# A change to a kernel

A Trainium2 kernel in raw Bass. Each change is traced through the code before it is run; then its result is given, and at the end why.

## The inputs

The reference program's inputs, by name, type and shape:

~~~text
x: float32 [2, 1024, 256]
ctx_1024: float32 [2, 77, 256]
fside_1x16xSxS2_0: float32 [1, 16, 1024, 77]
mask_BxS2_bk0: bool [2, 77]
g_xattn: float32 [4]
g_ffn: float32 [4]
L0_xattn_Wq: float32 [256, 256]
L0_xattn_bq: float32 [256]
L0_xattn_Wk: float32 [256, 256]
L0_xattn_bk: float32 [256]
L0_xattn_Wv: float32 [256, 256]
L0_xattn_bv: float32 [256]
L0_xattn_Wp: float32 [256, 256]
L0_xattn_bp: float32 [256]
L0_ffn_W_fc: float32 [1024, 256]
L0_ffn_b_fc: float32 [1024]
L0_ffn_A_fc: float32 [16, 256]
L0_ffn_B_fc: float32 [1024, 16]
L0_ffn_W_proj: float32 [256, 1024]
L0_ffn_b_proj: float32 [256]
L0_ffn_A_proj: float32 [16, 1024]
L0_ffn_B_proj: float32 [256, 16]
L1_xattn_W_a: float32 [256, 256]
L1_xattn_W_p: float32 [100, 256]
L1_xattn_V_p: float32 [1, 100]
L1_ffn_ln_g: float32 [256]
L1_ffn_ln_b: float32 [256]
L1_ffn_w_qkv_l: float32 [256, 1536]
L1_ffn_w_out_l: float32 [512, 256]
L1_ffn_null_q: float32 [256]
L1_ffn_rt_q: float32 [1, 256]
L1_ffn_rt_kv: float32 [1, 256]
L1_ffn_rms_g: float32 [256]
L1_ffn_w_q_h: float32 [256, 512]
L1_ffn_w_kv_h: float32 [256, 8, 128]
L1_ffn_null_kv: float32 [2, 8, 64]
L1_ffn_w_out_h: float32 [512, 256]
L2_xattn_w_sim: float32 [768]
L2_xattn_b_sim: float32 [1]
L2_xattn_W_qv: float32 [1024, 256]
L2_xattn_b_qv: float32 [256]
L2_ffn_wf: float32 [256, 256]
L2_ffn_uf: float32 [256, 256]
L2_ffn_bf: float32 [256]
L2_ffn_wi: float32 [256, 256]
L2_ffn_ui: float32 [256, 256]
L2_ffn_bi: float32 [256]
L2_ffn_wc: float32 [256, 256]
L2_ffn_uc: float32 [256, 256]
L2_ffn_bc: float32 [256]
L2_ffn_wo: float32 [256, 256]
L2_ffn_uo: float32 [256, 256]
L2_ffn_bo: float32 [256]
L2_ffn_in_c: float32 [256]
L3_xattn_q_w: float32 [256, 256]
L3_xattn_q_b: float32 [256]
L3_xattn_k_w: float32 [256, 256]
L3_xattn_k_b: float32 [256]
L3_xattn_v_w: float32 [256, 256]
L3_xattn_v_b: float32 [256]
L3_xattn_o_w: float32 [256, 256]
L3_xattn_o_b: float32 [256]
L3_ffn_gate_w: float32 [16, 256]
L3_ffn_w1: float32 [16, 256, 128]
L3_ffn_w3: float32 [16, 256, 128]
L3_ffn_w2: float32 [16, 128, 256]
~~~

## The kernel

This version passes the check below. Parts that the changes do not touch are left out, as marked.

~~~python
from contextlib import ExitStack
import numpy as np
import concourse.bass as bass
from concourse import mybir
F32 = mybir.dt.float32
BF16 = mybir.dt.bfloat16
U8 = mybir.dt.uint8
I32 = mybir.dt.int32
ALU = mybir.AluOpType
ACT = mybir.ActivationFunctionType
AX = mybir.AxisListType
P = 128
B, S, D = 2, 1024, 256
NT = B * S // P
HT = S // P
DC = D // P
# ... lines 17 to 21 left out
SK = {"A": SC + 1, "G": SC}
# ... lines 23 to 27 left out
HDH = H8 * DH
WINDOW = 64
HC = HDH // P
NQ, NKV = 256, 512
FETCH, SEQ_CAP = 9.0 / 8.0, 2048
NE, TOP, INTER = 16, 4, 128
# ... lines 34 to 52 left out
def columns(pack):
    at, out = 0, {}
# ... lines 55 to 60 left out
        self.eng, self.sem, self.base, self.k, self.i, self.per = eng, sem, 0, 0, None, 0
# ... lines 62 to 111 left out
def done(layer, name):
    total = 0
    for each, count in TOTALS[name].items():
        if each == layer:
            return total
        total += count
def build(nc, ins, out):
    ctx = ExitStack()
    with ctx:
        def sb(name, shape, dt=F32):
            return ctx.enter_context(nc.sbuf_tensor(name, shape, dt))
        sems = {}
        def sem(name):
            if name not in sems:
                sems[name] = ctx.enter_context(nc.semaphore(name))
            return sems[name]
# ... lines 128 to 131 left out
        mean = sb("mean", [P, NT, 1])
# ... lines 133 to 164 left out
        ps = ctx.enter_context(nc.psum_tensor("ps", [P, 8, 512], F32))
        ident = pk["const"]["ident"]
# ... lines 167 to 189 left out
        SHIFT_AT = 162
# ... lines 191 to 203 left out
        S_TILES, HPT = 4, 2
# ... lines 205 to 216 left out
        def s_psum(u):
            at = u % 2 * HPT * SC
# ... lines 219 to 251 left out
        def heads16_pe(pe, L):
# ... lines 253 to 270 left out
            def spread_values(part):
# ... lines 272 to 275 left out
                for k in range(NVB // 2):
                    r, g = VBLOCKS[part * NVB // 2 + k]
                    for j in range(2):
                        h = 2 * g + j
                        at = SHIFT_AT + r * P - h * SK[L]
# ... lines 281 to 284 left out
            def turn_x(n):
                if n == 1:
                    pe.wait_ge(s("xT_ready"), 1 + done(L, "xT_ready"))
                if n >= 2:
                    pe.wait_ge(s("pT_ready"), 2 * (2 * n - 4) + 1 + done(L, "pT_ready"))
                for b in range(B):
                    pe.wait_ge(s("xn_ready"), nth(n, B, b) + done(L, "xn_ready"))
                    for c in range(DC):
                        mm = nc.tensor.transpose(ps[:, XT_BANK, c * D + b * P:c * D + (b + 1) * P],
                                                 A["xn"][:, b, c * P:(c + 1) * P], ident)
                mm.then_inc(s("xT_ps"), 1)
            def queries(n, co):
                pe.wait_ge(s("xT_ready"), nth(n, 1, 0) + done(L, "xT_ready"))
# ... lines 298 to 307 left out
            def scores(g):
# ... lines 309 to 319 left out
                for c in range(DC):
                    at = c * HPT * SC
# ... lines 322 to 328 left out
            def turn_p(k, xs):
# ... lines 330 to 334 left out
                pe.wait_ge(s("xT_ready"), xs + done(L, "xT_ready"))
# ... lines 336 to 415 left out
        def heads16_act(act, L):
# ... lines 417 to 422 left out
            def normed(n):
                for b in range(B):
                    t = n + b * HT
                    nc.scalar.activation(A["xn"][:, b, :], x[:, t, :], ACT.Identity, bias=A["nm"][:, t, :],
                                         scale=rstd[:, t, :]).then_inc(s("xn_ready"), 1)
            def take_x(n):
                act.wait_ge(s("xT_ps"), nth(n, 1, 0) + done(L, "xT_ps"))
                nc.scalar.copy(A["xnT"], ps[:, XT_BANK, :].rearrange("p (c n) -> p c n", c=DC)).then_inc(s("xT_ready"), 1)
# ... lines 431 to 562 left out
        def heads16_dve(dve, L):
# ... lines 564 to 569 left out
            def normed(n):
                for b in range(B):
                    t = n + b * HT
                    ve.tensor_scalar(A["xn"][:, b, :], x[:, t, :], mean[:, t, :], rstd[:, t, :],
                                     ALU.subtract, ALU.mult).then_inc(s("xn_ready"), 1)
# ... lines 575 to 624 left out
            dve.wait_ge(s("xT_ps"), 1 + done(L, "xT_ps"))
# ... lines 626 to 633 left out
            for g in range(NG16 + 2):
# ... lines 635 to 645 left out
                if L == "A" and g == 1:
                    dve.wait_ge(s("xT_ps"), 2 + done(L, "xT_ps"))
# ... lines 648 to 670 left out
        def norm_var_dve(dve, tiles):
# ... lines 672 to 674 left out
            mean_, rstd_ = (by_batch(v[:, :, 0])[:, :, tiles] for v in (mean, rstd))
# ... lines 676 to 693 left out
        BW = carve([("xn", (B, D)), ("xnT", (DC, B * P)), ("hT", (FC, B * P)), ("tmp", (B, D))])
# ... lines 695 to 701 left out
        QCOLS = 512
        ABSMAX_ROW, ABSMAX_ALL = ps[0:2, 0, 320:320 + P], ps[:, 0, 320:322]
        def ffn_quant_pool(pool, q):
            gp, link = nc.gpsimd, chain_pool.link
            j, step = divmod(q, 4)
            k, at = j // 4, j % 4 * QCOLS
            w, d = pk["B"][("fc", "proj")[k]][:, at:at + QCOLS], quant[:, at:at + QCOLS]
# ... lines 709 to 743 left out
        def ffn_pe(pe):
            w, lo = pk["B"], pk["lora"]
# ... lines 746 to 748 left out
            for j in range(4):
                mm = nc.tensor.matmul(ps[:, j, :], lo["afc"][band[j], :], lo["bfcT"][band[j], :], start=True, stop=True)
            mm.then_inc(sem("B_lora"), 1)
            for k in range(2):
                for j in range(4):
                    mm = nc.tensor.matmul(ps[:, 4 + j, k * D:(k + 1) * D], lo["aproj"][band[j], k * P:(k + 1) * P],
                                          lo["bprojT"][band[j], :], start=True, stop=True)
            mm.then_inc(sem("B_lora"), 1)
            pe.wait_ge(sem("B_weights"), 1)
            def turn_x(n):
                for b in range(B):
                    pe.wait_ge(sem("xn_ready"), nth(n, B, b) + done("B", "xn_ready"))
                    for c in range(DC):
                        mm = nc.tensor.transpose(ps[:, 0, c * D + b * P:c * D + (b + 1) * P],
                                                 BW["xn"][:, b, c * P:(c + 1) * P], ident)
                mm.then_inc(sem("xT_ps"), 1)
            def pair(n, more, first=False):
                pe.wait_ge(sem("xT_ready"), nth(n, 1, 0) + done("B", "xT_ready"))
                for f in range(FC):
                    if first and f == FC - 2:
                        pe.wait_ge(sem("B_weights"), 2)
                    for c in range(DC):
                        mm = nc.tensor.matmul(ps[:, 1 + f // 2, f % 2 * D:(f % 2 + 1) * D],
                                              w["fc"][:, c * F0 + f * P:c * F0 + (f + 1) * P], BW["xnT"][:, c, :],
# ... lines 773 to 775 left out
                if more:
                    turn_x(n + 1)
# ... lines 778 to 784 left out
                    mm.then_inc(sem("y_ps"), 1)
            turn_x(0)
# ... lines 787 to 790 left out
        def ffn_act(act):
            def take_x(n):
                act.wait_ge(sem("xT_ps"), nth(n, 1, 0) + done("B", "xT_ps"))
                nc.scalar.copy(BW["xnT"], ps[:, 0, :].rearrange("p (c n) -> p c n", c=DC)).then_inc(sem("xT_ready"), 1)
            def pair(n, more):
# ... lines 796 to 799 left out
                if more:
                    take_x(n + 1)
            take_x(0)
# ... lines 803 to 805 left out
        def ffn_dve(dve):
            def normed(n):
                for b in range(B):
                    t = n + b * HT
                    nc.vector.tensor_scalar(BW["xn"][:, b, :], x[:, t, :], mean[:, t, :], rstd[:, t, :],
                                            ALU.subtract, ALU.mult).then_inc(sem("xn_ready"), 1)
            def pair(n, more):
                if more:
                    dve.wait_ge(sem("B_h_ps"), nth(n, FC // 2, 0))
                    normed(n + 1)
                for b in range(B):
                    dve.wait_ge(sem("y_ps"), nth(n, B, b) + done("B", "y_ps"))
                    finish(n + b * HT, ps[:, 5 + b, 0:D], rw["B"]["bproj"], 4, BW["tmp"][:, b, :], sem("x_new"))
            normed(0)
# ... lines 820 to 827 left out
        CW = carve([("xn", (2, B, D)), ("xnT", (2, DC, B * P)), ("hidT", (B * P,)), ("keys", (DC, B * SC)), ("score", (CG, B, CN, SC)),
# ... lines 829 to 831 left out
        def local_pe(pe):
            w = pk["C"]
            pe.wait_ge(sem("C_in"), LOADS["C"])
            for co in range(DC):
                for qi in range(DC):
                    mm = nc.tensor.transpose(ps[:, 7, qi * D + co * P:qi * D + (co + 1) * P],
                                             w["wa"][:, co * D + qi * P:co * D + (qi + 1) * P], ident)
# ... lines 839 to 845 left out
            def turn_x(n):
                for b in range(B):
                    pe.wait_ge(sem("xn_ready"), n * B + b + 1 + done("C", "xn_ready"))
                    for c in range(DC):
                        mm = nc.tensor.transpose(ps[:, n % 2, c * D + b * P:c * D + (b + 1) * P],
                                                 CW["xn"][:, n % 2, b, c * P:(c + 1) * P], ident)
                mm.then_inc(sem("xT_ps"), 1)
            def project_x(n):
                pe.wait_ge(sem("xT_ready"), n + 1 + done("C", "xT_ready"))
                for c in range(DC):
                    mm = nc.tensor.matmul(ps[0:PSZ, 2, 0:B * P], w["wp"][:, c * PSZ:(c + 1) * PSZ], CW["xnT"][:, n % 2, c, :],
# ... lines 857 to 862 left out
                for b in range(B):
                    for c in range(DC):
                        mm = nc.tensor.matmul(ps[:, 3 + n % 2, b * SC:(b + 1) * SC], CW["xnT"][:, n % 2, c, b * P:(b + 1) * P],
# ... lines 866 to 871 left out
            def turn_a(g, r):
                for k in range(4):
                    mm = nc.tensor.transpose(ps[0:SC, (6, 2)[r], k * P:(k + 1) * P],
                                             CW["dist"][:, g, (k % B) * CN + 2 * r + k // B, :], ident)
# ... lines 876 to 883 left out
                                     start=True, stop=True).then_inc(sem("y_ps"), 1)
            turn_x(0)
            for n in range(HT):
                if n + 1 < HT:
                    turn_x(n + 1)
# ... lines 889 to 895 left out
        def local_act(act):
# ... lines 897 to 900 left out
            def take_x(n):
                act.wait_ge(sem("xT_ps"), n + 1 + done("C", "xT_ps"))
                nc.scalar.copy(CW["xnT"][:, n % 2], ps[:, n % 2, :].rearrange("p (c n) -> p c n", c=DC)).then_inc(sem("xT_ready"), 1)
# ... lines 904 to 923 left out
                    act.wait_ge(sem("y_ps"), 4 * (r + 1) + done("C", "y_ps"))
                nc.scalar.copy(CW["aT"][0:SC, r, :], ps[0:SC, (6, 2)[r], :]).then_inc(sem("aT_ready"), 1)
            take_x(0)
            for n in range(HT):
                if n + 1 < HT:
                    take_x(n + 1)
# ... lines 930 to 940 left out
        def local_dve(dve):
# ... lines 942 to 947 left out
            def normed(n):
                for b in range(B):
                    t = n + b * HT
                    ve.tensor_scalar(CW["xn"][:, n % 2, b, :], x[:, t, :], mean[:, t, :], rstd[:, t, :],
                                     ALU.subtract, ALU.mult).then_inc(sem("xn_ready"), 1)
# ... lines 953 to 989 left out
                        dve.wait_ge(sem("y_ps"), (2 * g + r) * 4 + k + B + done("C", "y_ps"))
# ... lines 991 to 993 left out
            normed(0)
            normed(1)
# ... lines 996 to 998 left out
            for n in range(HT - 2):
                dve.wait_ge(sem("xT_ps"), n + 1 + done("C", "xT_ps"))
                normed(n + 2)
# ... lines 1002 to 1014 left out
        EW = carve([("xn", (2, B, D)), ("hqT", (2, DC * B * P)), ("ehT", (2, DC * B * P)), ("aT", (3, B * P)), ("RT", (DC, B * SC)),
# ... lines 1016 to 1021 left out
        def sim_pe(pe):
# ... lines 1023 to 1035 left out
            def turn_x(n):
                if n >= 2:
                    pe.wait_ge(sem("xT_ready"), nth(n - 2, 1, 0) + done("E", "xT_ready"))
                for b in range(B):
                    pe.wait_ge(sem("xn_ready"), nth(n, B, b) + done("E", "xn_ready"))
                    for c in range(DC):
                        mm = nc.tensor.transpose(ps[:, n % 2, c * D + b * P:c * D + (b + 1) * P],
                                                 EW["xn"][:, n % 2, b, c * P:(c + 1) * P], ident)
                mm.then_inc(sem("xT_ps"), 1)
            def similarity(n):
                pe.wait_ge(sem("xT_ready"), nth(n, 1, 0) + done("E", "xT_ready"))
                for b in range(B):
                    at = (n % 2 * B + b) * SC
                    for c in range(DC):
                        mm = nc.tensor.matmul(ps[:, 2 + n // 2, at:at + SC], ET[:, n, c, b, :],
                                              EW["RT"][:, c, b * SC:(b + 1) * SC], start=c == 0, stop=c == DC - 1)
                mm.then_inc(sem("s_ps"), 1)
            def turn_a(i):
                pe.wait_ge(sem("E_soft"), i // EHALF + 1)
                if i < 2:
                    pe.wait_ge(sem("xT_ready"), nth(HT - 2 + i, 1, 0) + done("E", "xT_ready"))
                for b in range(B):
                    mm = nc.tensor.transpose(ps[0:SC, i % 2, b * P:(b + 1) * P], EW["sim"][:, i, b, :], ident)
# ... lines 1059 to 1084 left out
                mm.then_inc(sem("y_ps"), 1)
# ... lines 1086 to 1103 left out
            turn_x(0)
            for n in range(HT):
                if n + 1 < HT:
                    turn_x(n + 1)
# ... lines 1108 to 1146 left out
        def sim_act(act):
# ... lines 1148 to 1159 left out
            for n in range(HT):
                act.wait_ge(sem("xT_ps"), nth(n, 1, 0) + done("E", "xT_ps"))
                nc.scalar.copy(hflat[:, n * 4 * P:(n + 1) * 4 * P], ps[:, n % 2, :]).then_inc(sem("xT_ready"), 1)
# ... lines 1163 to 1180 left out
        def sim_dve(dve):
# ... lines 1182 to 1189 left out
            def normed(n):
                if n >= 2:
                    dve.wait_ge(sem("xT_ps"), nth(n - 2, 1, 0) + done("E", "xT_ps"))
                for b in range(B):
                    t = n + b * HT
                    ve.tensor_scalar(EW["xn"][:, n % 2, b, :], x[:, t, :], mean[:, t, :], rstd[:, t, :],
                                     ALU.subtract, ALU.mult).then_inc(sem("xn_ready"), 1)
# ... lines 1197 to 1222 left out
                    dve.wait_ge(sem("y_ps"), nth(i, B, b) + done("E", "y_ps"))
                    finish(i + b * HT, ps[:, 4 + i % 2 * 2 + b, 0:D], rw["E"]["bqv"], 2, EW["tmp"][:, b, :], sem("x_new"))
            normed(0)
            normed(1)
            link(ve.tensor_reduce(EW["pick"], ident.rearrange("p (g e) -> p g e", e=HB32)[:, :, 0], AX.X, ALU.add))
            for n in range(HT):
                if n + 2 < HT:
                    normed(n + 2)
# ... lines 1231 to 1246 left out
            link(ve.tensor_tensor(EW["wrm"], EW["wr"], by_t(mean), ALU.mult))
# ... lines 1248 to 1274 left out
        GW = carve([("xn", (FJ, B, D)), ("xnT", (2, DC, B, FJ * P)), ("gate", (B, 3, DC * FJ * P)), ("c1", (DC, FJ * P)), ("c2", (DC, FJ * P)),
                    ("t", (FJ, D)), ("y", (FJ, B, D)), ("bias", (2, 3 * DC)), ("c0", (DC,))])
        FY_BANK, FU_BANK, FU0_BANK = (7, 6), 0, 1
        def rnn_pe(pe):
# ... lines 1279 to 1288 left out
            def turn_x(s):
                for j in range(FJ):
                    n = s * FJ + j
                    if j == 0 and s >= 2:
                        pe.wait_ge(sem("F_ysum_ready"), (s - 1) * FJ)
                    if j:
                        pe.wait_ge(sem("xT_ready"), n + done("F", "xT_ready"))
                    for b in range(B):
                        pe.wait_ge(sem("xn_ready"), nth(n, B, b) + done("F", "xn_ready"))
                        for c in range(DC):
                            mm = nc.tensor.transpose(ps[:, 0, c * D + b * P:c * D + (b + 1) * P],
                                                     GW["xn"][:, j, b, c * P:(c + 1) * P], ident)
                    mm.then_inc(sem("xT_ps"), 1)
# ... lines 1302 to 1309 left out
            def from_x(s, b):
                for g in range(3):
# ... lines 1312 to 1319 left out
                    mm = gate_part(b, g, "w", GW["xnT"][:, s % 2, :, b])
# ... lines 1321 to 1326 left out
            def outputs(s):
                for j in range(FJ):
# ... lines 1329 to 1332 left out
                    for b in range(B):
                        for ci in range(DC):
                            nc.tensor.matmul(ps[:, FY_BANK[j], b * D:(b + 1) * D], GW["xnT"][:, s % 2, ci, b, j * P:(j + 1) * P],
                                             w["wo"][:, ci * D:(ci + 1) * D], start=ci == 0, stop=ci == DC - 1)
                pe.wait_ge(sem("F_c2_ready"), s + 1)
                if s + 1 < FS:
                    pe.wait_ge(sem("xT_ready"), (s + 2) * FJ + done("F", "xT_ready"))
# ... lines 1340 to 1343 left out
                mm.then_inc(sem("y_ps"), FJ)
            turn_x(0)
            pe.wait_ge(sem("xT_ready"), FJ + done("F", "xT_ready"))
            for s in range(FS):
# ... lines 1348 to 1351 left out
                if s + 1 < FS:
                    turn_x(s + 1)
                from_state(s)
                if s + 1 < FS:
                    pe.wait_ge(sem("xT_ready"), (s + 2) * FJ + done("F", "xT_ready"))
            outputs(FS - 1)
        def rnn_act(act):
            def take_x(s):
                for j in range(FJ):
                    act.wait_ge(sem("xT_ps"), s * FJ + j + 1 + done("F", "xT_ps"))
                    nc.scalar.copy(GW["xnT"][:, s % 2, :, :, j * P:(j + 1) * P],
                                   ps[:, 0, :].rearrange("p (c b n) -> p c b n", c=DC, b=B)).then_inc(sem("xT_ready"), 1)
# ... lines 1364 to 1376 left out
            take_x(0)
            for s in range(FS):
# ... lines 1379 to 1381 left out
                if s + 1 < FS:
                    take_x(s + 1)
                gates_of(s, 1)
            squash(FS - 1)
        def rnn_dve(dve):
# ... lines 1387 to 1398 left out
            def normed(s):
                if s:
                    dve.wait_ge(sem("xT_ps"), s * FJ + done("F", "xT_ps"))
                for j in range(FJ):
                    for b in range(B):
                        t = s * FJ + j + b * HT
                        ve.tensor_scalar(GW["xn"][:, j, b, :], x[:, t, :], mean[:, t, :], rstd[:, t, :],
                                         ALU.subtract, ALU.mult).then_inc(sem("xn_ready"), 1)
# ... lines 1407 to 1421 left out
                dve.wait_ge(sem("y_ps"), (s + 1) * FJ + done("F", "y_ps"))
# ... lines 1423 to 1433 left out
            normed(0)
            biases()
            normed(1)
            for s in range(FS):
                gated(s, 0)
                if s:
                    summed(s - 1)
                    if s + 1 < FS:
                        normed(s + 1)
# ... lines 1443 to 1458 left out
        flat32 = lambda v: v.rearrange("p g t -> p (g t)")
        def over_t(v):
            return v.rearrange("p (g o) -> p g o", o=1).to_broadcast([P, NG, HT])
        SPAN = S + P
        LB = carve([("xnT", (DC, SPAN)), ("kT", (HC, SPAN)), ("v", (HT, HDH))], big)
# ... lines 1464 to 1469 stand in the diff
        negrow = small[0:1, 320:320 + WINDOW]
        DEV = small[:, 400:400 + 3 * NT].rearrange("p (k n) -> p k n", k=3)
        NSLOT = NKV + NQ
        HB = carve([("sel", (B, HT, NSLOT // 2)), ("xqT", (DC, NQ)), ("xkT", (DC, NKV)), ("kT", (HC, NKV)),
                    ("v", (NKV // P, HDH))], big)
        SEL16 = HB["sel"].bitcast(mybir.dt.float16)
        slots16 = sb("slots16", [P, NKV], mybir.dt.float16)[:, :]
        token16 = sb("token16", [P, NT, 2], mybir.dt.float16)
        tokens = sb("tokens", [P, B, 2, NQ // P])
        onek = sb("onek", [P, B, NKV // P])
        lane = sb("lane", [P, 1])[:, :]
        slot_idx = sb("slot_idx", [P, B, NSLOT // P], mybir.dt.uint32)
        ONE_STEP = 2.0 ** 24
        GATHERED = [hall[:, b * NSLOT // P:(b + 1) * NSLOT // P, :] for b in range(B)]
        HWK = carve([("qT", (HC, NQ)), ("selT", (2, S)), ("p", (2, 2, NKV)), ("pT", (2, 2 * NKV)), ("oT", (HC, P)), ("routed", (2, D)),
# ... lines 1485 to 1494 left out
        QK_BANK = [1, 2, 3, 4, 7, 0]
        V_BANK = [1, 2, 3, 4, 0, 7, 5, 6]
        NV = HT
        X_AT = P // 2
        def light_dve(dve):
# ... lines 1500 to 1503 left out
            half, var, mean_ = small[:, 256:256 + NT], small[:, 272:272 + NT], mean[:, :, 0]
# ... lines 1505 to 1510 left out
            link(ve.tensor_scalar(DEV[:, 0, :], var, EPS, None, ALU.add))
            link(ve.tensor_scalar(DEV[:, 1, :], var, 1.0 + EPS, EPS * EPS, ALU.mult, ALU.add))
            ve.tensor_scalar(DEV[:, 2, :], var, float(D), None, ALU.mult).then_inc(sem("var"), 1)
            dve.wait_ge(sem("std"), 1 + done("D", "std"))
            link(ve.reciprocal(DEV[:, 0:2, :], DEV[:, 0:2, :]))
            sT, eT, flow = LW["sT"][0:NR], LW["eT"][0:NR], RT["flow"][0:NR]
            group, turned, which = RT["group"][0:NR], RT["turned"][0:NR], RT["which"][0:NR]
            m, c, th, part, ln, kv = (RT["col"][0:NR, j:j + 1] for j in range(6))
            level = sT[:, P:P + 1]
            power, fraction = (SHARE_BITS[0:NR, j:j + 1] for j in range(2))
            keff = [min(k * FETCH, SEQ_CAP) for k in (NQ, NKV)]
# ... lines 1522 to 1528 stand in the diff
            def token_scores():
                for t in range(NT):
                    if t >= 2:
                        dve.wait_ge(sem("D_h_read"), 2 * (t - 1))
                    for k, rt in enumerate(("rtq", "rtkv")):
                        ve.scalar_tensor_tensor(out=LW["junk"][:, t % 2, k, :], in0=x[:, t, :], scalar=mean[:, t, :], in1=r[rt],
                                                op0=ALU.subtract, op1=ALU.mult,
                                                accum_out=s_cols[:, t + k * NT, :]).then_inc(sem("D_h_read"), 1)
            def row_scales():
                dve.wait_ge(sem("D_h_read"), 2 * NT)
                s = RT["s"].rearrange("p (k b) t -> p k (b t)", k=2)
                ve.tensor_tensor(s, s, DEV[:, 0:1, :].to_broadcast([P, 2, NT]), ALU.mult).then_inc(sem("D_h_read"), 1)
                norm = RT["ssq"]
                link(ve.tensor_tensor(norm, DEV[:, 2, :], DEV[:, 0, :], ALU.mult))
                link(ve.tensor_scalar(norm, norm, 1e-12, None, ALU.max))
                link(ve.reciprocal(norm, norm))
                link(ve.tensor_tensor(norm, norm, DEV[:, 0, :], ALU.mult))
# ... lines 1546 to 1552 left out
            def route_setup():
                level0 = [float(np.log(np.float32(S)) - np.log(np.float32(k))) for k in keff]
                for rr, k in enumerate((NQ, NKV)):
                    link(ve.memset(RT["k"][:, rr * B:(rr + 1) * B], float(k)))
                link(ve.tensor_reduce(which, ident[0:NR, 0:NR].rearrange("p (g t) -> p g t", g=NG), AX.X, ALU.add))
# ... lines 1558 to 1605 left out
            def take_v(b):
                for j in range(NV):
                    dve.wait_ge(sem("D_v_ps"), nth(b, NV, j))
                    ve.tensor_copy(LB["v"][:, j, :], ps[:, V_BANK[j], :]).then_inc(sem("D_v_ready"), 1)
                    if j == 3:
                        heads = lambda p0, lo: ps[p0:p0 + WINDOW, 1:5, :].rearrange("p k (h n) -> p (k h) n", h=2)[:, :, lo:lo + WINDOW]
# ... lines 1612 to 1615 left out
            def row_max(n, u):
                dve.wait_ge(sem("s_ps"), nth(n, 2, u) + done("D", "s_ps"))
                ve.tensor_reduce(LW["nm"][:, u, :], ps[:, 1 + 2 * u:3 + 2 * u, :].rearrange("p k (h s) -> p (k h) s", h=2),
                                 AX.X, ALU.max, negate=True).then_inc(sem("D_nm_ready"), 1)
            def weigh_sum(n, u):
                dve.wait_ge(sem("p_ready"), nth(n, 2, u) + done("D", "p_ready"))
                ve.reciprocal(LW["rs"][:, u, :], LW["sum"][:, u, :]).then_inc(sem("rs_ready"), 1)
            def update(n):
                dve.wait_ge(sem("D_scaled"), n + 1)
                dve.wait_ge(sem("y_ps"), nth(n, 1, 0) + done("D", "y_ps"))
                ve.scalar_tensor_tensor(out=x[:, n, :], in0=ps[:, 0, 0:D], scalar=gates[:, 5:6], in1=x[:, n, :],
                                        op0=ALU.mult, op1=ALU.add).then_inc(sem("D_x_light"), 1)
            def between(b, i, slot):
                if b:
                    ranks(4 * i + 2 * slot, 2)
                elif i % 2 == 0:
                    if slot == 0:
                        spell_start(i // 2)
                    else:
                        rounds(i // 2 * SPELL, 2)
                else:
                    rounds(i // 2 * SPELL + (2 if slot == 0 else 5), 3 if slot == 0 else 2)
            def tile(b, i):
                n, more = b * HT + i, i + 1 < HT
# ... lines 1640 to 1645 stand in the diff
                if i:
                    update(n - 1)
                if more:
# ... lines 1649 to 1659 stand in the diff
                else:
                    for i in range(HT // 2, SPELLS):
                        spell_start(i)
                        rounds(i * SPELL, SPELL)
                    final_scores()
# ... lines 1665 to 1667 left out
                    ve.tensor_copy(flat32(RT["sc"]), ps[:, 5, 0:NR]).then_inc(sem("D_sc_taken"), 1)
                    dve.wait_ge(sem("D_sc_taken"), 1)
                    selected_ones()
                row_max(b * HT, 0)
                row_max(b * HT, 1)
                weigh_sum(b * HT, 0)
                for i in range(HT):
                    tile(b, i)
                update(b * HT + HT - 1)
        def light_act(act):
            w = pk["D"]
            eT, sT = LW["eT"][0:NR], LW["sT"][0:NR]
            th, ln = (RT["col"][0:NR, j:j + 1] for j in (2, 4))
            def route_exp(i):
                act.wait_ge(sem("D_y_shift"), i + 1)
                nc.scalar.activation(eT, eT, ACT.Exp).then_inc(sem("D_e"), 1)
            def route_ln():
                act.wait_ge(sem("D_t"), 1)
                nc.scalar.activation(ln, th, ACT.Ln).then_inc(sem("D_ln"), 1)
            def take_x(n):
                act.wait_ge(sem("xT_ps"), n + 1 + done("D", "xT_ps"))
                spans = [(0, P, X_AT + n % HT * P)]
                if n % HT == 0:
# ... lines 1691 to 1697 stand in the diff
                act.wait_ge(sem("D_k_ps"), nth(b, NQK, g))
                bank = QK_BANK[g % len(QK_BANK)]
                if g < len(QGROUPS):
                    c, half = QGROUPS[g]
                    a = nc.scalar.activation(LW["qT"][:, c, half * 512:(half + 1) * 512], ps[:, bank, :], ACT.Copy, scale=DH ** -0.5)
                else:
                    c, half = KGROUPS[g - len(QGROUPS)]
                    a = nc.scalar.copy(LB["kT"][:, c, X_AT + half * 512:X_AT + (half + 1) * 512], ps[:, bank, :])
                a.then_inc(sem("D_k_ready"), 1)
            def take_pT(n, u):
                act.wait_ge(sem("pT_ps"), nth(n, 2, u) + done("D", "pT_ps"))
                nc.scalar.copy(LW["pT"][:, u, :].rearrange("p (k n) -> p k n", k=2), ps[:, 5:7, :]).then_inc(sem("pT_ready"), 1)
            def exps(n, u):
                act.wait_ge(sem("D_nm_ready"), nth(n, 2, u))
                for h in range(4):
                    a = nc.scalar.activation(LW["p"][:, u, h, :], ps[:, 1 + 2 * u + h % 2, h // 2 * D:(h // 2 + 1) * D],
                                             ACT.Exp, bias=LW["nm"][:, u, h % 2 * 2 + h // 2:h % 2 * 2 + h // 2 + 1],
                                             accum_out=LW["sum"][:, u, h:h + 1])
                a.then_inc(sem("p_ready"), 1)
            def take_o(n, u):
                act.wait_ge(sem("o_ps"), nth(n, 2, u) + done("D", "o_ps"))
                nc.scalar.copy(LW["oT"][:, 2 * u:2 * u + 2, :].rearrange("p c n -> p (c n)"),
                               ps[:, 7, u * D:(u + 1) * D]).then_inc(sem("on_ready"), 1)
            def tile(b, i):
                n, more = b * HT + i, i + 1 < HT
# ... lines 1723 to 1727 left out
                    take_o(n - 1, 1)
                if more:
                    exps(n + 1, 0)
                if b == 0 and i % 2 == 0:
                    route_exp(i // 2)
# ... lines 1733 to 1744 stand in the diff
                        if HT // 2 + g // 4 < SPELLS:
                            route_exp(HT // 2 + g // 4)
                        else:
                            route_ln()
                            act.wait_ge(sem("D_y_shift"), SPELLS + 1)
# ... lines 1750 to 1753 left out
        def light_pool(pool):
            def share(n, u):
                pool.wait_ge(sem("rs_ready"), nth(n, 2, u) + done("D", "rs_ready"))
                for half in range(2):
                    heads = slice(2 * half, 2 * half + 2)
                    nc.gpsimd.tensor_tensor(LW["p"][:, u, heads, :], LW["p"][:, u, heads, :],
                                            LW["rs"][:, u, heads].rearrange("p (h o) -> p h o", o=1).to_broadcast([P, 2, 2 * P]),
                                            ALU.mult).then_inc(sem("pn_ready"), 1)
            for n in range(NT):
                share(n, 0)
                share(n, 1)
        def light_pe(pe):
            w = pk["D"]
# ... lines 1767 to 1782 stand in the diff
                if g < len(QGROUPS):
                    (c, half), col = QGROUPS[g], 0
                else:
                    (c, half), col = KGROUPS[g - len(QGROUPS)], HDH
                at, col = X_AT + half * 512, col + c * P
                for ci in range(DC):
                    mm = nc.tensor.matmul(ps[:, bank, :], w["wqkv"][:, ci * 3 * HDH + col:ci * 3 * HDH + col + P],
                                          LB["xnT"][:, ci, at:at + 512], start=ci == 0, stop=ci == DC - 1)
                mm.then_inc(sem("D_k_ps"), 1)
            def project_v(b, j):
# ... lines 1793 to 1796 left out
                at = j * P if j else S
                for ci in range(DC):
                    mm = nc.tensor.matmul(ps[:, V_BANK[j], :], LB["xnT"][:, ci, at:at + P],
                                          w["wqkv"][:, ci * 3 * HDH + 2 * HDH:(ci + 1) * 3 * HDH], start=ci == 0, stop=ci == DC - 1)
                mm.then_inc(sem("D_v_ps"), 1)
            def scores(b, i, u):
                n = b * HT + i
                for pos in range(2):
# ... lines 1805 to 1808 left out
                    for wnd in range(2):
                        lo, hi = wnd * WINDOW, wnd * WINDOW + 3 * WINDOW
                        if i == 0 and wnd == 0:
                            lo += WINDOW
                        if i == HT - 1 and wnd == 1:
                            hi -= WINDOW
                        for k in range(2):
                            hd, half = 4 * u + 2 * pos + k, slice(k * DH, (k + 1) * DH)
                            mm = nc.tensor.matmul(ps[wnd * WINDOW:(wnd + 1) * WINDOW, 1 + 2 * u + k, pos * D + lo:pos * D + hi],
                                                  LW["qT"][half, hd // 2, i * P + wnd * WINDOW:i * P + (wnd + 1) * WINDOW],
                                                  LB["kT"][half, hd // 2, i * P + lo:i * P + hi], start=True, stop=True,
                                                  skip_group_check=True)
                mm.then_inc(sem("s_ps"), 1)
            def turn_p(n, u):
                if n or u:
                    pe.wait_ge(sem("pT_ready"), nth(n, 2, u) - 1 + done("D", "pT_ready"))
                for h in range(4):
                    if h % 2 == 0:
                        pe.wait_ge(sem("pn_ready"), nth(n, 4, 2 * u + h // 2) + done("D", "pn_ready"))
                    for k in range(2):
                        m = 2 * h + k
                        mm = nc.tensor.transpose(ps[:, 5 + m // 4, m % 4 * P:(m % 4 + 1) * P],
                                                 LW["p"][:, u, h, k * P:(k + 1) * P], ident)
                mm.then_inc(sem("pT_ps"), 1)
            def weigh_v(n, i, u):
# ... lines 1834 to 1836 left out
                for pair in range(2):
                    for k in range(2):
                        for j in range(2):
                            h = 2 * pair + j
                            hd = 4 * u + h
                            mm = nc.tensor.matmul(ps[j * DH:(j + 1) * DH, 7, u * D + pair * P:u * D + (pair + 1) * P],
                                                  LB["v"][:, (i + k) % HT, hd * DH:(hd + 1) * DH],
                                                  LW["pT"][:, u, (2 * h + k) * P:(2 * h + k + 1) * P], start=k == 0, stop=k == 1,
                                                  skip_group_check=True)
                mm.then_inc(sem("o_ps"), 1)
            def project(n):
                if n:
                    pe.wait_ge(sem("D_x_light"), n)
                for c in range(HC):
                    if c % 2 == 0:
                        pe.wait_ge(sem("on_ready"), nth(n, 2, c // 2) + done("D", "on_ready"))
                    mm = nc.tensor.matmul(ps[:, 0, 0:D], LW["oT"][:, c, :], w["wout"][:, c * D:(c + 1) * D],
                                          start=c == 0, stop=c == HC - 1)
                mm.then_inc(sem("y_ps"), 1)
            def tile(b, i):
                n, more = b * HT + i, i + 1 < HT
                turn_p(n, 0)
                if more:
                    scores(b, i + 1, 0)
# ... lines 1861 to 1873 stand in the diff
                    pe.wait_ge(sem("D_h_read"), 2 * NT + 1)
                    nc.tensor.transpose(ps[0:NR, 5, 0:P], flat32(RT["s"]), ident).then_inc(sem("D_sT_ps"), 1)
                for j in range(NV):
                    project_v(b, j)
                pe.wait_ge(sem("D_blocked"), b + 1)
# ... lines 1879 to 1881 left out
                if b == 1:
                    pe.wait_ge(sem("D_sc"), 1)
                    nc.tensor.transpose(ps[:, 5, 0:NR], LW["eT"][0:NR, 0:P], ident[0:NR, 0:NR]).then_inc(sem("D_sT_ps"), 1)
# ... lines 1885 to 1926 left out
        def route_pool(pool):
# ... lines 1928 to 1930 left out
            for n in range(NT):
                gp.tensor_scalar(hall[:, n, :], x[:, n, :], mean[:, n, :], RT["scale"][:, n:n + 1], ALU.subtract, ALU.mult
# ... lines 1933 to 1947 left out
        def route_sp(sp):
            sp.wait_ge(sem("D_sc"), 1)
            sp.dma_start(score_rows, LW["eT"][0:NR, 0:P]).then_inc(sem("rows_out"), 16)
# ... lines 1951 to 1961 left out
        def heavy_dve(dve):
# ... lines 1963 to 1966 left out
            def onehot(b, t):
                for k, lo, hi in ((1, 0, NKV), (0, NKV, NSLOT)):
                    ve.tensor_scalar(SEL16[:, b, t, lo:hi], slots16[:, 0:hi - lo], pos_cols[:, b * HT + t + k * NT, :], None,
                                     ALU.is_equal).then_inc(sem("D_onehot"), 1)
            def take_columns(b):
# ... lines 1972 to 1975 left out
                for h in range(2):
                    ve.tensor_scalar(tokens[:, b, h, :], pairs[:, KC:, 0], -float(b * S + h * 512), None, ALU.add).then_inc(sem("D_slots"), 1)
# ... lines 1978 to 1980 left out
            def take_v(b):
                for k, bank in VH_BANK.items():
                    dve.wait_ge(sem("D_vh_ps"), b * KC + list(VH_BANK).index(k) + 1)
# ... lines 1984 to 2110 left out
        def heavy_pe(pe):
# ... lines 2112 to 2119 left out
            def turn_keys(b):
                pe.wait_ge(sem(ROWS_LANDED[b][0]), 16 * (NSLOT // P if b else KC))
                for m in range(KC):
                    for c in range(DC):
                        mm = nc.tensor.transpose(ps[:, c, m * P:(m + 1) * P], GATHERED[b][:, m, c * P:(c + 1) * P], ident)
                mm.then_inc(sem("D_gather_ps"), 1)
            def turn_queries(b):
                if b == 0:
                    pe.wait_ge(sem(ROWS_LANDED[b][1]), 16 * QC)
                for c in range(DC):
                    for m in range(QC):
                        mm = nc.tensor.transpose(ps[:, 2, c * NQ + m * P:c * NQ + (m + 1) * P],
                                                 GATHERED[b][:, KC + m, c * P:(c + 1) * P], ident)
# ... lines 2133 to 2152 left out
            def project_v(b, k):
                if k >= 2:
                    pe.wait_ge(sem("D_kh"), nth(b, HC, KH_BANK.index(VH_BANK[k])))
# ... lines 2156 to 2175 left out
            def turn_p(b, u):
# ... lines 2177 to 2180 left out
                for j in range(2):
                    for k in range(KC):
                        mm = nc.tensor.transpose(ps[:, 4 + j, k * P:(k + 1) * P], HWK["p"][:, u % 2, j, k * P:(k + 1) * P], ident)
                mm.then_inc(sem("D_phT_ps"), 1)
            def weigh_v(b, u):
# ... lines 2186 to 2192 left out
                for j in range(2):
                    nc.tensor.matmul(ps[j * DH:(j + 1) * DH, bank, P:2 * P], HWK["rs"][:, u % 2, j:j + 1].to_broadcast([P, DH]), ident,
# ... lines 2195 to 2202 left out
                nc.tensor.matmul(ps[:, bank, 0:P], HWK["A"][:, u % 2, :], ident, start=False, stop=True,
# ... lines 2204 to 2265 left out
        MW = carve([("pr", (NT, NE)), ("gt", (NT, NE)), ("eq", (NT, NE)), ("cum", (NT, NE)), ("mcs", (NT, NE)), ("nm", (NT,)),
                    ("slot", (NT, NE)),
                    ("top", (NT, 8)), ("u8", (NT, 8)), ("c16", (4, NT)), ("hi", (NT, TOP)), ("hi16", (NT * TOP // 2,)), ("lo16", (NT * TOP // 2,)), ("gate", (TOP, NT)),
# ... lines 2269 to 2278 left out
        HN = carve([("lo", (P * TOP // 2,)), ("hi", (NJ * TOP // 2,))], route)
# ... lines 2280 to 2283 left out
        LO16, HI16 = (HN[k].bitcast(F16).rearrange("p (n k) -> p n k", k=TOP) for k in ("lo", "hi"))
        XT_ALL = packs["F"][:, 0:HT * DC * B * P].rearrange("p (n k) -> p n k", n=HT)
        tile_idx = sb("tile_idx", [P, NJ], mybir.dt.uint32)
        back_idx = sb("back_idx", [P, NT, TOP], mybir.dt.uint32)
        expert_at = sb("expert_at", [1, NJ], mybir.dt.int32)
        NFS, NBB = 4, 4
        FIRST_T = NT // 2
        NJT = (B * S * TOP + NE * (P - 1)) // P
# ... lines 2292 to 2302 left out
        def gate_turn(pe, n):
            pe.wait_ge(sem("x_new"), B * (n + 1) + done("G", "x_new"))
            if n >= 3:
                pe.wait_ge(sem("xT_ready"), nth(n - 3, 1, 0) + done("H", "xT_ready"))
            for b in range(B):
                for c in range(DC):
                    mm = nc.tensor.transpose(ps[:, n % 3, c * D + b * P:c * D + (b + 1) * P],
                                             x[:, n + b * HT, c * P:(c + 1) * P], ident)
            mm.then_inc(sem("xT_ps"), 1)
# ... lines 2312 to 2315 left out
        def gate_logits(pe, n):
            pe.wait_ge(sem("xT_ready"), nth(n, 1, 0) + done("H", "xT_ready"))
# ... lines 2318 to 2323 left out
        def gate_copy(act, n):
            act.wait_ge(sem("xT_ps"), nth(n, 1, 0) + done("H", "xT_ps"))
            nc.scalar.copy(XT_ALL[:, n, :], ps[:, n % 3, :]).then_inc(sem("xT_ready"), 1)
        FETCH_AHEAD = NJ1 + 23
        IN_LOOP = {NJ1 + at + k: (t, k) for t, at in enumerate((14, 20, 25)) for k in range(TOP)}
        def moe_pe(pe):
# ... lines 2330 to 2345 left out
            for t in range(NT):
# ... lines 2347 to 2352 left out
                if t == NHOT:
                    pe.wait_ge(sem("H_step"), 4)
                    nc.tensor.transpose(EJ_ROW, MW["ej"], ident).then_inc(sem("H_table_ps"), 1)
            def turn_rows(j):
# ... lines 2357 to 2361 left out
                for c in range(DC):
                    mm = nc.tensor.transpose(ps[:, XT_B[j % 2], c * P:(c + 1) * P], fetched(j)[:, c * P:(c + 1) * P], ident)
                mm.then_inc(sem("H_gT_ps"), 1)
            def gate_up(j, at):
# ... lines 2366 to 2368 left out
                for c in range(DC):
                    mm = nc.tensor.matmul(ps[:, GU_B[j % 2], 0:2 * INTER], MW["xT"][:, j % 2, c * P:(c + 1) * P],
                                          big[:, bass.ds(at + c * 2 * INTER, 2 * INTER)], start=c == 0, stop=c == DC - 1)
                mm.then_inc(sem("H_gu_ps"), 1)
            def turn_act(j):
# ... lines 2374 to 2376 left out
                nc.tensor.transpose(ps[:, AT_B[j % 2], 0:P], MW["act"][:, j % 2, :], ident).then_inc(sem("H_aT_ps"), 1)
            def down(j, at):
# ... lines 2379 to 2381 left out
                nc.tensor.matmul(ps[:, YT_B[j % 2], 0:D], MW["actT"][:, j % 2, :], big[:, bass.ds(at + EW2, D)],
# ... lines 2383 to 2392 left out
            at = {0: expert(0)}
            turn_rows(1)
            gate_up(0, at[0])
            for j in range(NJT):
                if j + 2 < NJT:
                    turn_rows(j + 2)
                if j + 1 < NJT:
                    at[j + 1] = expert(j + 1)
                    gate_up(j + 1, at[j + 1])
                turn_act(j)
                if j:
                    down(j - 1, at.pop(j - 1))
            down(NJT - 1, at.pop(NJT - 1))
# ... lines 2406 to 2432 left out
        def moe_dve(dve):
# ... lines 2434 to 2437 left out
            link(ve.tensor_tensor(MW["mcs"], per_t(mean[:, :, 0]), per_e(COLSUM), ALU.mult))
# ... lines 2439 to 2442 left out
            ve.scalar_tensor_tensor(out=MW["nm"], in0=mean[:, :, 0], scalar=-1.0, in1=rstd[:, :, 0], op0=ALU.mult,
# ... lines 2444 to 2494 left out
            u4, hi = MW["u8"][:, :, 0:TOP], MW["hi"]
            hi16, lo16 = (MW[k].bitcast(F16).rearrange("p (t k) -> p t k", k=TOP) for k in ("hi16", "lo16"))
            link(ve.tensor_scalar(hi, u4, 1.0 / P, -(P + 1) / (2.0 * P), ALU.mult, ALU.add))
            link(ve.tensor_scalar(hi, hi, MAGIC, None, ALU.add))
            link(ve.tensor_scalar(hi16, hi, -MAGIC, None, ALU.add))
# ... lines 2500 to 2643 left out
        def _(sp):
# ... lines 2645 to 2656 left out
            def load_bands():
                src, at = ins["pack_lora"], 0
                for name, whole, step in (("afc", D, lambda j: j // 2), ("bfcT", F0, lambda j: j % 2),
                                          ("aproj", F0, lambda j: j), ("bprojT", D, lambda j: 0)):
                    n = pk["lora"][name].shape[1]
                    for j in range(4):
                        sp.dma_start(pk["lora"][name][j * HB32:j * HB32 + RANK, :],
                                     src[:, at + step(j) * n:at + (step(j) + 1) * n]).then_inc(sem("B_in"), 16)
# ... lines 2665 to 2734 left out
        def _(dve):
# ... lines 2736 to 2751 left out
            dve.wait_ge(sem("D_x_light"), NT)
# ... lines 2753 to 2767 left out
def kernel(**inputs):
# ... lines 2769 to 2828 left out
    ins = {k[3:]: nc.dram_tensor(k, a.shape, mybir.dt.from_np(a.dtype), kind="ExternalInput").ap()
# ... lines 2830 to 2833 left out
~~~

## The check

Each version is built for the chip and then run in the instruction-level simulator with its race detector on. The run must end, and the outputs must be finite and agree with the reference within bounds. A version can fail by a data race, a semaphore race, a deadlock, NaN or inf, wrong values, a read of memory that it has not written, or a refusal by the build. The simulator fills memory that was never written with NaN and refuses most reads of bytes that still belong to an earlier tile.

## Change 1, to the kernel above

~~~diff
--- before.py
+++ after.py
@@ -1464,6 +1464,9 @@
         LW = carve([("qT", (HC, S)), ("p", (2, 4, 2 * P)), ("pT", (2, 8 * P)), ("oT", (HC, P)), ("nm", (2, 4)), ("sum", (2, 4)),
                     ("rs", (2, 4)), ("sT", (P + 1,)), ("eT", (P + 1,))])
         LW["xn"] = LW["oT"].rearrange("p (j c) n -> p j (c n)", j=2)
+        xn_next = sb("xn_next", [P, 2, D])
+        light_xn = lambda n: LW["xn"][:, n % 2, :] if n < HT else xn_next[:, n % 2, :]
+        light_xT_ps = lambda n: ps[:, 5 + n % 2, 0:DC * P] if n < HT else ps[:, 0, D:D + DC * P]
         LW["junk"] = LW["p"].rearrange("p (j c) h n -> p j c (h n)", c=1)[:, :, 0, 0:2 * D].rearrange("p j (k n) -> p j k n", k=2)
         RROW = [big[:, 0:S], big[:, S:2 * S], dpack[:, 0:S], dpack[:, S:2 * S]]
         RJUNK = dpack[:, 2 * S:3 * S]
@@ -1522,7 +1525,7 @@
             def normed(n):
                 if n % HT >= 2:
                     dve.wait_ge(sem("xT_ps"), n - 1 + done("D", "xT_ps"))
-                ve.tensor_scalar(LW["xn"][:, n % 2, :], x[:, n, :], mean[:, n, :], DEV[:, 1, n:n + 1],
+                ve.tensor_scalar(light_xn(n), x[:, n, :], mean[:, n, :], DEV[:, 1, n:n + 1],
                                  ALU.subtract, ALU.mult).then_inc(sem("xn_ready"), 1)
             def blocked_row():
                 link(ve.memset(negrow, NEG))
@@ -1640,6 +1643,8 @@
                 weigh_sum(n, 1)
                 if more:
                     row_max(n + 1, 0)
+                if b == 0:
+                    normed(HT + i)
                 between(b, i, 0)
                 if more:
                     weigh_sum(n + 1, 0)
@@ -1649,11 +1654,11 @@
                     row_max(n + 1, 1)
                 between(b, i, 1)
             for b in range(B):
-                for i in range(HT):
-                    normed(b * HT + i)
-                    if b == 0 and i == 1:
-                        blocked_row()
                 if b == 0:
+                    for i in range(HT):
+                        normed(i)
+                        if i == 1:
+                            blocked_row()
                     token_scores()
                     row_scales()
                     route_setup()
@@ -1691,7 +1696,7 @@
                     spans = [(0, X_AT, X_AT + S)] + spans
                 for lo, hi, at in spans:
                     for c in range(DC):
-                        a = nc.scalar.activation(LB["xnT"][:, c, at:at + hi - lo], ps[:, 5 + n % 2, c * P + lo:c * P + hi],
+                        a = nc.scalar.activation(LB["xnT"][:, c, at:at + hi - lo], light_xT_ps(n)[:, c * P + lo:c * P + hi],
                                                  ACT.Identity, scale=w["lng"][:, c:c + 1], bias=w["lnb"][:, c:c + 1])
                 a.then_inc(sem("xT_ready"), 1)
             def take_qk(b, g):
@@ -1733,12 +1738,16 @@
                 take_pT(n, 1)
                 if not more:
                     take_o(n, 0)
+                if b == 0:
+                    take_x(HT + i)
+                if not more:
                     take_o(n, 1)
             act.wait_ge(sem("var"), 1 + done("D", "var"))
             nc.scalar.activation(DEV, DEV, ACT.Sqrt).then_inc(sem("std"), 1)
             for b in range(B):
-                for i in range(HT):
-                    take_x(b * HT + i)
+                if b == 0:
+                    for i in range(HT):
+                        take_x(i)
                 for g in range(NQK):
                     take_qk(b, g)
                     if b == 1 and g % 4 == 1:
@@ -1767,16 +1776,16 @@
             pe.wait_ge(sem("D_in"), LOADS["D"])
             def turn_x(n):
                 pe.wait_ge(sem("xn_ready"), n + 1 + done("D", "xn_ready"))
-                if n % HT >= 2:
-                    pe.wait_ge(sem("xT_ready"), n - 1 + done("D", "xT_ready"))
+                if n % HT >= 2 or n > HT:
+                    pe.wait_ge(sem("xT_ready"), (n - 1 if n < HT else n) + done("D", "xT_ready"))
                 for c in range(DC):
-                    mm = nc.tensor.transpose(ps[:, 5 + n % 2, c * P:(c + 1) * P], LW["xn"][:, n % 2, c * P:(c + 1) * P], ident)
+                    mm = nc.tensor.transpose(light_xT_ps(n)[:, c * P:(c + 1) * P], light_xn(n)[:, c * P:(c + 1) * P], ident)
                 mm.then_inc(sem("xT_ps"), 1)
             def project_qk(b, g):
                 if g == 0:
                     pe.wait_ge(sem("xT_ready"), b * HT + HT + done("D", "xT_ready"))
-                    if b:
-                        pe.wait_ge(sem("D_x_light"), b * HT)
+                if b and g == QK_BANK.index(0):
+                    pe.wait_ge(sem("D_x_light"), b * HT)
                 if g >= len(QK_BANK):
                     pe.wait_ge(sem("D_k_ready"), nth(b, NQK, g - len(QK_BANK)))
                 bank = QK_BANK[g % len(QK_BANK)]
@@ -1861,13 +1870,16 @@
                 if i:
                     weigh_v(n - 1, i - 1, 1)
                     project(n - 1)
+                if b == 0:
+                    turn_x(HT + i)
                 turn_p(n, 1)
                 if more:
                     scores(b, i + 1, 1)
                 weigh_v(n, i, 0)
             for b in range(B):
-                for i in range(HT):
-                    turn_x(b * HT + i)
+                if b == 0:
+                    for i in range(HT):
+                        turn_x(i)
                 for g in range(NQK):
                     project_qk(b, g)
                 if b == 0:
~~~

### Trace

1. The hunks, in order.
- LW hunk: a new SBUF tensor `xn_next` [128, 2, 256] F32, 2048 bytes per partition. `light_xn(n)` picks `LW["xn"]` for n < 8 and `xn_next` after. `light_xT_ps(n)` picks bank 5 or 6 for n < 8, and bank 0 columns 256:512 after.
- `normed`: the output becomes `light_xn(n)`.
- DVE `tile`: for b == 0, `normed(HT + i)` after `row_max(n + 1, 0)`.
- DVE main loop: the eight `normed` calls remain for b == 0 only.
- `take_x`: reads `light_xT_ps(n)`.
- ACT `tile`: `take_x(HT + i)` after `take_pT(n, 1)`, and between the two `take_o` calls at i = 7.
- ACT main loop: `take_x` for b == 0 only.
- PE `turn_x`: new operands; the `xT_ready` wait becomes n for n > 8.
- `project_qk`: the `D_x_light` wait moves from g = 0 to g = 5.
- PE `tile`: `turn_x(HT + i)` after `project(n - 1)`. The PE main loop turns only b == 0 up front.

2. SBUF: `xn_next` slots. Trip i = 0: DVE writes slot 0 in `normed(8)`; 8 % 8 < 2, so no wait, and this is the first use. i = 1 writes slot 1. i = 2: `normed(10)` waits for `xT_ps` ≥ 9, which is `turn_x(8)`, the reader of slot 0. i = 7: `normed(15)` waits for 14, that is `turn_x(13)`, reader of slot 1. PE waits `xn_ready` ≥ n + 1 before reading. Each slot is written before its read and freed before its rewrite. The growth is 2 KiB; the total cannot be formed from the printed lines.

3. Could `normed(8..15)` read stale inputs? It reads `x[:, n, :]` for n = 8..15. In batch 0 `update` writes only x[:, 0..7]. `DEV[:, 1, :]` was also read after the tile loop before the change, and later there than now. The inputs are the same.

4. Could `take_x(8..15)` overwrite `LB["xnT"]` while batch 0 still reads it? Its readers are `project_qk` and `project_v`, both queued on PE before `tile(0, 0)`. `take_x(8)` waits for `turn_x(8)`, which is after them on PE, and the Trainium skill's TensorE page says MATMULs start and complete in program order. So the readers have ended. `RROW` shares columns 0:2048 of `big`, but its `ranks` work belongs to the tiles of b = 1, after the batch 1 projections. No new overlap appears there.

5. Deadlock around the new links, middle trip i = 3, n = 3. DVE: `normed(11)` needs `xT_ps` ≥ 10, from `turn_x(9)` in PE tile 1. PE: `turn_x(11)` needs `xn_ready` ≥ 12 and `xT_ready` ≥ 11, the latter from `take_x(10)` at the end of ACT tile 2. ACT: `take_x(11)` needs `xT_ps` ≥ 12, and follows `take_pT(3, 1)`, which needs `turn_p(3, 1)`, after `turn_x(11)` on PE. DVE reaches `normed(11)` after `row_max(4, 0)`, whose scores PE issues before `turn_x(11)`. No cycle. Last trip i = 7: `turn_x(15)` needs `xn_ready` ≥ 16 and `xT_ready` ≥ 15; both come. Then `project_qk(1, 0)` needs `xT_ready` ≥ 16, given by `take_x(15)`.

6. The wait moved in `project_qk`. `QK_BANK = [1, 2, 3, 4, 7, 0]`, so index(0) is 5. For b = 1, g = 0..3 write banks 1 to 4 and g = 4 bank 7 before any `D_x_light` wait. Banks 1 to 4 were read by `row_max` and `exps` of tile 7; PE waits on `pn_ready`, downstream of those, in `turn_p(7, ·)`. Bank 7 was read by `take_o(7, ·)`, which `project(7)` awaits through `on_ready`. Bank 0 is covered at g = 5 by `D_x_light` ≥ 8. Later bank 0 use at g = 11 is behind both that and `D_k_ready`.

7. Accumulation bits in bank 0. `project(n - 1)` runs its four matmuls with `start=c == 0, stop=c == HC - 1` back to back; `turn_x(HT + i)` comes after the group closes. Clearing the bank's bits then harms no open sum, and the data in columns 0:256 stays. Values are therefore not damaged by the flag.

8. Bank 0 between engines. Columns 0:256 hold the projection, columns 256:512 the transposes: the bytes are disjoint, but both lie in one 2 KiB bank on all four quadrants. The Trainium skill's PSUM page says a TensorE write and a VectorE or ScalarE access to one bank × quadrant collide even on disjoint columns, and that guarding goes by bank and quadrant. Question: is the DVE read in `update(n - 1)` ordered with the PE write in `turn_x(HT + i)`?

9. Run i = 1, n = 1. PE: `project(0)` writes bank 0 and increments `y_ps` to 1, then `turn_x(9)` waits `xn_ready` ≥ 10 and `xT_ready` ≥ 9. DVE: `normed(9)` comes before `update(0)`: the tile runs `normed(HT + i)`, `between`, `weigh_sum(n + 1, 0)`, then `update(n - 1)`. So `xn_ready` = 10 says nothing about `update(0)`. `xT_ready` = 9 comes from `take_x(8)` on ACT, in the earlier tile. `D_x_light` ≥ 1, which would prove `update(0)` over, is awaited only by `project(1)`, in the next PE tile. In the other direction `update(0)` waits `D_scaled` and `y_ps` ≥ 1, which `project(0)` raises before `turn_x(9)`. Neither direction is ordered.

10. Middle trip, i = 4: `project(3)` waited `D_x_light` ≥ 3, so updates 0..2 are over; `turn_x(12)` then writes bank 0 while `update(3)` may read columns 0:256. The same at i = 7 with `update(6)` and `turn_x(15)`. Before the change b = 1 turns used banks 5 and 6, so this pair is new.

11. ACT against bank 0. `take_x(HT + i)` reads bank 0 after `turn_x(HT + i)`; nothing printed orders it with `update(n - 1)`, another reader of that bank. At i = 7 the order is `take_o(7, 0)`, `take_x(15)`, `take_o(7, 1)`. `project(7)` starts c = 0 on `on_ready` for `take_o(7, 0)` alone, so its write of columns 0:256 has no printed wait for `take_x(15)`'s read. The ACT lines before `take_o(n - 1, 1)` and PE's batch ending are left out, but step 9 does not rest on them.

12. `turn_x(8)` at i = 0: bank 0 was last used by `project_v(0, 4)` and its copy in `take_v`. `normed(8)` is behind tile 0's `weigh_sum`. The call site of `take_v` is left out; no fault is claimed.

13. Weighing. SBUF slots, counts, operands and accumulation close. Bank 0 is shared by PE writes, a DVE read and an ACT read with no edge between `turn_x(HT + i)` and `update(n - 1)` from i = 1 on. The bytes are disjoint, so an address-only view would pass it; by bank it is an unordered conflict on every schedule. The forecast is a race report on PSUM bank 0, with the doubt resting on whether conflicts are judged by bank.

Verdict before the run: it fails with a data race (chance of passing: 39 in 100).

### Result

The version failed with a data race.

~~~text
PsumBankConflict: PSUM bank conflict (core 0): DVE READ(ps) and the earlier PE WRITE(ps) both use PSUM bank 0, partitions 0-31, and nothing orders them: the earlier instruction is PE instruction #1257 and engine DVE is only synchronized with PE instructions through #1255.
Prior Instruction I-4745 :  PE Matmult out=[dt.float32@ps_set+384:[[4096, 128], [1, 128]]] in=[dt.float32@pack_const_set:[[904, 128], [1, 128]], dt.float32@xn_next_set+384:[[512, 128], [1, 128]]] start_tensor_calc=True stop_tensor_calc=True is_transpose=True tile_size=(128, 128) tile_position=(0, 0)  update:S[xT_ps]++1
Current Instruction I-11665 : DVE TensorScalarPtr wait:S[y_ps]>=49 out=[dt.float32@x_set:[[4096, 128], [1, 256]]] in=[dt.float32@ps_set:[[4096, 128], [1, 256]], dt.float32@gates_set+5:[[8, 128], [1, 1]], dt.float32@x_set:[[4096, 128], [1, 256]]] op0=AluOpType.mult reverse0=False op1=AluOpType.add reverse1=False apply_transpose=False is_tensor_scalar_addr=False is_scalar_tensor_tensor=True is_tensor_tensor_scan=False negate_second_output=False  update:S[D_x_light]++1
~~~

## Trying a fix

Step 9 found it. The PE write to `ps` +384 from `xn_next` +384 is the second transpose of an odd turn, likely `turn_x(9)` (#1257); DVE's read under `y_ps` ≥ 49 is likely `update(0)`. PE must await `D_x_light`; step 11's `take_x(15)` needs mending too.

~~~diff
--- before.py
+++ after.py
@@ -1737,9 +1737,8 @@
                     route_exp(i // 2)
                 take_pT(n, 1)
-                if not more:
-                    take_o(n, 0)
                 if b == 0:
                     take_x(HT + i)
                 if not more:
+                    take_o(n, 0)
                     take_o(n, 1)
             act.wait_ge(sem("var"), 1 + done("D", "var"))
@@ -1779,4 +1778,6 @@
                 if n % HT >= 2 or n > HT:
                     pe.wait_ge(sem("xT_ready"), (n - 1 if n < HT else n) + done("D", "xT_ready"))
+                if n > HT:
+                    pe.wait_ge(sem("D_x_light"), n - HT)
                 for c in range(DC):
                     mm = nc.tensor.transpose(light_xT_ps(n)[:, c * P:(c + 1) * P], light_xn(n)[:, c * P:(c + 1) * P], ident)
~~~

`turn_x(HT + i)` now follows `update(i - 1)`, and `take_x(HT + i)` inherits that order. With `take_x(15)` ahead of `take_o(7, 0)`, the `on_ready` wait in `project(7)` covers its read. The new risk is deadlock: `update(i - 1)` follows `weigh_sum(n + 1, 0)`, whose scores PE issues before the turn, so no cycle shows. Left-out waits and a hidden second conflict keep some doubt. Chance of passing: 85 in 100.

The patched version passed the check.

The pass confirms that the two edits together leave no conflict that the check reports; the patched version was not run on a chip. The wait cures the reported fault and gives up the overlap of `turn_x(HT + i)` with `update(i - 1)`. Moving `take_x` mends a second place, but no run tested it alone. "PE must await" is too strong: a wait of `update` on `xT_ready` would also order the pair, though no run tried it. The message bears out both "likely" readings: DVE writes `x_set` at offset 0, which is `x[:, 0, :]` and so `update(0)`. The PE write comes two instructions after #1255, the last that DVE is synchronized with, where `turn_x(9)` follows `project(0)`.

## Why change 1 failed

The Trainium skill's PSUM page decides the case: accesses by two engines are to be kept apart by bank and quadrant, even on disjoint columns. Before the change, the tile loop's PE write to bank 0 was `project`, which waits on `D_x_light`. On a chip an overlap would do harm: that page measured such a pair as `PSUM_COLLISION`, and colliding readers mostly got wrong data.

The trace in hindsight. The forecast was right, and steps 8 and 9 decided it. The result settles step 13's doubt, since conflicts are judged by bank. Step 9 counts `y_ps` from this layer's offset, so its 1 is the message's 49, with an offset of 48. Step 4's remark on `RROW` and step 12's on `take_v` rest on left-out lines, as do step 6's use of `project(7)`, whose call is not printed, and part of step 11. Step 11's second conflict, ACT's read in `take_x` against `update` and `project(7)`, was not reported.

To carry over. When a change puts a second use into the free columns of a PSUM bank, check that any two accesses by different engines to that bank and quadrant are ordered, one way or the other, even where the columns are disjoint. A wait on an earlier PE instruction does not cover a PE write issued after it.
